# A change to a kernel

A Trainium2 kernel in raw Bass. Each change is traced through the code before it is run; then its result is given, and at the end why.

## The inputs

From the reference program:

~~~python
kernel_name = 'mk_adaln_d1_jaxref_r8_e7e124'
~~~

The reference program's inputs, by name, type and shape:

~~~text
L0_attn_hidden_states: float32 [8, 256, 128]
L0_attn_ln1_g: float32 [128]
L0_attn_ln1_b: float32 [128]
L0_attn_wq: float32 [128, 128]
L0_attn_bq: float32 [128]
L0_attn_wk: float32 [128, 128]
L0_attn_bk: float32 [128]
L0_attn_wv: float32 [128, 128]
L0_attn_bv: float32 [128]
L0_attn_wproj: float32 [128, 128]
L0_attn_bproj: float32 [128]
L0_attn_ln2_g: float32 [128]
L0_attn_ln2_b: float32 [128]
L0_attn_w1: float32 [128, 512]
L0_attn_b1: float32 [512]
L0_attn_w2: float32 [512, 128]
L0_attn_b2: float32 [128]
L0_ffn_Wg: float32 [8, 128, 128]
L0_ffn_Wu: float32 [8, 128, 128]
L0_ffn_Wd: float32 [8, 128, 128]
L0_ffn_Wr: float32 [128, 8]
L0_ffn_temperature: float32 [1]
L0_c: float32 [8, 128]
L0_wmod: float32 [128, 768]
~~~

## The kernel

This version passes the check below. Parts that the changes do not touch are left out, as marked.

~~~python
import struct
from contextlib import ExitStack
import concourse.bass as bass
from concourse import mybir
from concourse.alu_op_type import AluOpType as ALU
F32 = mybir.dt.float32
BF16 = mybir.dt.bfloat16
F32R = mybir.dt.float32r
ACT = mybir.ActivationFunctionType
AX_X = mybir.AxisListType.X
P = 128
B, S, D = 8, 256, 128
TPB = S // P
NT = B * TPB
NH, HD = 16, 8
H2 = NH // 2
WIN = 64
PAD = WIN // 4
LINE = S + 2 * PAD
TERMS = 6
DEEP = 3
ROWS = HD * TERMS
MROWS = ROWS + 2
VC = 2 * HD
FF = 4
E = 8
GT = 4
NG = NT // GT
GW = GT * P
LAG = 6
PIECES = 4
EPS = 1e-5
SCALE = float(HD) ** -0.5
CA, SA, GA, GB = range(4)
LN1G, LN1B, BQ, BK, BV, LN2G, LN2B, B1 = range(8)
ZONE_MID = 0.36787944117144233
ZONE_LOW = 0.21231792754821915
ZONE_HIGH = 0.5
TWO_ONES = struct.unpack("f", struct.pack("I", 0x3F803F80))[0]
def build(nc, x, wqkvp, w1, w2, wg, wu, wd, wr, temp, c_t, wmod, cols, rows, ident, alpha, vmask,
          earlier, out):
    ctx = ExitStack()
    def sb(name, shape, dt=F32):
        return ctx.enter_context(nc.sbuf_tensor(name, shape, dt))
    def sem(name):
        return ctx.enter_context(nc.semaphore(name))
# ... lines 47 to 50 left out
    def after(s, n):
        return (max(n, 0) if isinstance(n, int) else n) + ahead_by.get(s.name, 0)
    def apart(eng):
        eng.sem_inc(waits_met, 1)
    def ds(i, n):
        return slice(i, i + n) if isinstance(i, int) else bass.ds(i, n)
    with ctx:
# ... lines 58 to 68 left out
        col = sb("col", [P, 7 + FF])
# ... lines 70 to 104 left out
        ctxt = sb("ctxt", [P, S])
# ... lines 106 to 116 left out
        with ExitStack() as attention:
            vb = [attention.enter_context(nc.sbuf_tensor(f"vb{i}", [P, 2, NH, 2, 2, VC], F32)) for i in range(2)]
            qst = [[attention.enter_context(nc.sbuf_tensor(f"qst{i}{eo}", [P, H2, LINE], BF16)) for eo in range(2)]
                   for i in range(DEEP)]
            kst = [attention.enter_context(nc.sbuf_tensor(f"kst{i}", [P, H2, LINE], BF16)) for i in range(DEEP)]
# ... lines 122 to 127 left out
        bk = [ctx.enter_context(nc.psum_tensor(f"bank{i}", [P, 512], F32)) for i in range(8)]
        psa, psb, (psv, pst), (w0b, w1b) = bk[0:2], bk[2:4], bk[4:6], bk[6:8]
        scr = nc.dram_tensor("stack_scratch", [B, 2, TERMS, P, LINE], BF16, kind="Internal").ap()
# ... lines 131 to 136 left out
        ones_ready = sem("ones_ready")
# ... lines 138 to 145 left out
        x1t_ready = sem("x1t_ready")
        x1v_ready = sem("x1v_ready")
        qk_done, qk_ready = sem("qk_done"), sem("qk_ready")
        parts_step = sem("parts_step")
        q_written, k_written = sem("q_written"), sem("k_written")
        stack_ready = sem("stack_ready")
        v_done, v_ready = sem("v_done"), sem("v_ready")
        a_done, max_done = sem("a_done"), sem("max_done")
        mp_step = sem("mp_step")
        mt_done, mt_ready = sem("mt_done"), sem("mt_ready")
        mrow_ready = sem("mrow_ready")
        b_done, exp_done = sem("b_done"), sem("exp_done")
        pv_done = sem("pv_done")
        pvs_ready, pt_done = sem("pvs_ready"), sem("pt_done")
        norm_step = sem("norm_step")
        ctx_done, ctxt_ready = sem("ctx_done"), sem("ctxt_ready")
        proj_done, att_ready = sem("proj_done"), sem("att_ready")
# ... lines 163 to 182 left out
        ahead = [att_ready, ctxt_ready, proj_done, ctx_done, norm_step, exp_done, pv_done, pvs_ready, pt_done,
                 h2t_ready, t2_done]
# ... lines 185 to 199 left out
        def _(sp):
            def write_parts(b):
                sp.wait_ge(parts_step, after(parts_step, 3 * (b + 1)))
                for t0, n, k, src in ((0, 3, 0, parts[:, 0:1, 0, :].broadcast_to([P, 3, LINE])),
                                      (3, 2, 0, parts[:, 1:2, 0, :].broadcast_to([P, 2, LINE])),
                                      (5, 1, 0, parts[:, 2:3, 0, :]),
                                      (0, 3, 1, parts[:, :, 1, :]),
                                      (3, 2, 1, parts[:, 0:2, 1, :]),
                                      (5, 1, 1, parts[:, 0:1, 1, :])):
                    dst = scr[b, k].rearrange("t p n -> p t n")
                    sp.dma_start(dst[:, t0:t0 + n, :], src).then_inc((q_written, k_written)[k], 16)
            def read_stacks(b):
                n = b % DEEP
                if b >= DEEP:
                    sp.wait_ge(b_done, after(b_done, 8 * (b - DEEP + 1)))
                for k, stack, written in ((0, qst[n][0], q_written), (1, kst[n], k_written),
                                          (0, qst[n][1], q_written)):
                    sp.wait_ge(written, after(written, 48 * (b + 1)))
                    rows_of = scr[b, k].rearrange("t (d h) n -> (t d) h n", h=NH)
                    for r in range(2):
                        sp.dma_start(stack[64 * r:64 * r + ROWS], rows_of[:, H2 * r:H2 * r + H2, :]
                                     ).then_inc(stack_ready, 16)
            def write_mrow(b, hf):
                sp.wait_ge(mt_ready, after(mt_ready, 2 * b + hf + 1))
                for par in range(2):
                    for part in range(2):
                        r, at = 64 * par + ROWS + part, 16 * part + 8 * par
                        sp.dma_start(qst[b % DEEP][hf][r:r + 1, :, 32 * hf:32 * hf + S], mt[at:at + 8, :]
                                     ).then_inc(mrow_ready, 16)
            x_v = x.rearrange("p (t d) -> p t d", t=NT)
            sp.dma_start(xs[:, 0:2], x_v[:, 0:2]).then_inc(x_first, 16)
            sp.dma_start(cts[:], c_t).then_inc(c_loaded, 16)
            sp.dma_start(wms[:], wmod.rearrange("p (c d) -> p c d", c=6)).then_inc(c_loaded, 16)
            for dst, src in ((col, cols), (row, rows.rearrange("o (r d) -> o r d", r=2).broadcast_to([P, 2, D])),
                             (idf, ident)):
                sp.dma_start(dst[:], src).then_inc(small_loaded, 16)
            sp.dma_start(xs[:, 2:NT], x_v[:, 2:NT]).then_inc(x_rest, 16)
            sp.dma_start(wa[:], wqkvp.rearrange("p (c d) -> p c d", c=4)).then_inc(wa_loaded, 16)
            for dst, src in ((alph, alpha), (vmsk, vmask)):
                sp.dma_start(dst[:], src).then_inc(small_loaded, 16)
            write_parts(0)
            sp.wait_ge(ones_ready, after(ones_ready, 2 * DEEP))
            read_stacks(0)
            write_parts(1)
            write_mrow(0, 0)
            read_stacks(1)
            def load_late():
                for dst, src in ((w1s, w1.rearrange("p (c d) -> p c d", c=FF)),
                                 (w2s, w2.rearrange("p (c d) -> p c d", c=FF)),
                                 (wgs, wg.rearrange("p (e i) -> p e i", e=E)),
                                 (wus, wu.rearrange("p (e i) -> p e i", e=E)),
                                 (wds, wd.rearrange("p (e d) -> p e d", e=E)), (wrs, wr),
                                 (temps, temp.rearrange("(o n) -> o n", o=1).broadcast_to([P, 1])),
                                 (earl, earlier.rearrange("o e f -> o e f").broadcast_to([P, E, E]))):
                    sp.dma_start(dst[:], src).then_inc(late_loaded, 16)
            def step(b):
                write_mrow(b, 1)
                if b == 0:
                    write_parts(2)
                elif b + 2 < B:
                    read_stacks(b + 2)
                if b + 1 < B:
                    write_mrow(b + 1, 0)
                if b == 0:
                    read_stacks(2)
                if b + 3 < B:
                    write_parts(b + 3)
                if b == B - 2:
                    load_late()
            for b in range(B):
                step(b)
            out_v = out.rearrange("b (k p) d -> p (b k) d", p=P)
            with sp.Fori(0, NG) as g:
                sp.wait_ge(fin_step, after(fin_step, 2 * g + 2))
                apart(sp)
                sp.dma_start(out_v[:, ds(GT * g, GT)], fin[:]).then_inc(out_stored, 16)
            sp.wait_ge(out_stored, after(out_stored, 16 * NG))
        @block.tensor
        def _(pe):
            def keep_busy(n):
                for _ in range(n):
                    pe.matmul(psv[:, S:2 * S], ones[:, 0:P], ones[:], start=True, stop=True)
            def modulation(b, bank):
                pe.wait_ge(scb_ready, after(scb_ready, 1 if b < 2 else 2))
                pe.matmul(bank[:], scb[:, b, :], wms[:, 0:4, :], start=True, stop=True).then_inc(mod_done, 1)
            def transpose_x(b):
                pe.wait_ge(ln_dve, after(ln_dve, 14 * (b + 1)))
                for k in range(TPB):
                    m = pe.transpose(w0b[:, k * P:(k + 1) * P], x1h[:, k, :], idf[:])
                m.then_inc(xt_done, 1)
            def project_qk(b):
                n = b % 2
                pe.wait_ge(x1t_ready, after(x1t_ready, 2 * (b + 1)))
                pe.matmul(w0b[:, 0:LINE], wa[:, 0, :], x1t[n][:], start=True, stop=True)
                pe.matmul(w1b[:, 0:LINE], wa[:, 1, :], x1t[n][:], start=True, stop=True
                          ).then_inc(qk_done, 1)
            def project_v(b, eo):
                n = b % 2
                pe.wait_ge(x1v_ready, after(x1v_ready, b + 1))
                for sel in range(2):
                    j, at = 2 * eo + sel, 32 * eo + P * sel
                    m = pe.matmul(w0b[:, j * P:(j + 1) * P], x1v[n][:, at:at + P], wa[:, 2, :],
                                  start=True, stop=True)
                m.then_inc(v_done, 1)
            def spans(g):
                eo, par, sel = g // 4, g // 2 % 2, g % 2
                return par, [(half, 32 * (4 * sel + 2 * half + eo)) for half in range(2)]
            def scores_a(b, g):
                pe.wait_ge(stack_ready, after(stack_ready, 96 * (b + 1)))
                if g == 0:
                    pe.wait_ge(mt_ready, after(mt_ready, 2 * b))
                else:
                    pe.wait_ge(max_done, after(max_done, 8 * b + g - 1))
                par, halves = spans(g)
                eo, n = g // 4, b % DEEP
                rows_ = slice(64 * par, 64 * par + ROWS)
                for h2 in range(H2):
                    for half, at in halves:
                        m = pe.matmul(psa[g % 2][WIN * half:WIN * half + WIN, WIN * h2:WIN * h2 + WIN],
                                      qst[n][eo][rows_, h2, at:at + WIN], kst[n][rows_, h2, at:at + WIN],
                                      start=True, stop=True)
                m.then_inc(a_done, 1)
            def scores_b(b, g):
                pe.wait_ge(mrow_ready, after(mrow_ready, 128 * b + 64 * (g // 4 + 1)))
                if g:
                    pe.wait_ge(exp_done, after(exp_done, 8 * b + g - 1))
                par, halves = spans(g)
                bank, eo, n = psb[g % 2], g // 4, b % DEEP
                rows_ = slice(64 * par, 64 * par + MROWS)
                for h2 in range(H2):
                    for half, at in halves:
                        m = pe.matmul(bank[WIN * half:WIN * half + WIN, WIN * h2:WIN * h2 + WIN],
                                      kst[n][rows_, h2, at:at + WIN], qst[n][eo][rows_, h2, at:at + WIN],
                                      start=True, stop=True)
                m.then_inc(b_done, 1)
            def transpose_m(b, hf, bank):
                pe.wait_ge(mp_step, after(mp_step, 4 * b + 2 * hf + 2))
                for sel in range(2):
                    m = pe.transpose(bank[0:32, 64 * sel:64 * sel + 64].bitcast(BF16),
                                     mp[:, sel].rearrange("p c a h -> p (c a h)"), idb[:])
                m.then_inc(mt_done, 1)
            def probs_v(b, gp):
                n = b % 2
                pe.wait_ge(exp_done, after(exp_done, 8 * b + 2 * gp + 2))
                pe.wait_ge(v_ready, after(v_ready, 4 * (b + 1)))
                eo, par = gp // 2, gp % 2
                if par == 0:
                    pe.wait_ge(pvs_ready, after(pvs_ready, 2 * b + eo))
                for hg in range(2):
                    for sel in range(2):
                        for ct in range(4):
                            h2, at = 4 * hg + ct, S * par + P * hg + WIN * sel
                            m = pe.matmul(psv[32 * ct:32 * ct + 32, at:at + WIN],
                                          vb[n][:, eo, H2 * par + h2, sel, :, :], prob[par][:, h2, sel, :],
                                          start=True, stop=True)
                m.then_inc(pv_done, 1)
            def turn_sums(b, eo):
                pe.wait_ge(pvs_ready, after(pvs_ready, 2 * b + eo + 1))
                pe.wait_ge(norm_step, after(norm_step, 3 * (2 * b + eo)))
                for k in range(4):
                    m = pe.transpose(pst[:, k * P:(k + 1) * P], pvs[:, k, :], idf[:])
                m.then_inc(pt_done, 1)
            def gather_context(b):
                pe.wait_ge(norm_step, after(norm_step, 6 * (b + 1)))
                for eo in range(2):
                    for half in range(2):
                        at = 32 * eo + WIN * half
                        dst = w1b[:, at:at + 2 * P].rearrange("p (s q) -> p s q", s=2)[:, :, 0:WIN]
                        m = pe.matmul(dst, ctxn[:, eo, half, :], idf[:], start=(eo == half == 0), stop=True,
                                      skip_group_check=True)
                m.then_inc(ctx_done, 1)
            def project_out(b):
                pe.wait_ge(ctxt_ready, after(ctxt_ready, b + 1))
                for k in range(TPB):
                    m = pe.matmul(w1b[:, k * P:(k + 1) * P], ctxt[:, k * P:(k + 1) * P], wa[:, 3, :],
                                  start=True, stop=True)
                m.then_inc(proj_done, 1)
            def turn_tokens(g):
                pe.wait_ge(xh2_ready, after(xh2_ready, g + 1))
                if g == 0:
                    pe.wait_ge(mt_ready, after(mt_ready, 2 * B))
                elif g == 1:
                    pe.wait_ge(max_done, after(max_done, 8 * B))
                else:
                    pe.wait_ge(h2t_ready, after(h2t_ready, g - 1))
                for k in range(GT):
                    m = pe.transpose(psa[g % 2][:, k * P:(k + 1) * P], xh2[g % 2][:, k, :], idf[:])
                m.then_inc(t2_done, 1)
            def first(g, c):
                pe.wait_ge(h2t_ready, after(h2t_ready, g + 1))
                if g:
                    pe.wait_ge(gelu_done, after(gelu_done, FF * (g - 1) + c + 1))
                elif c < 2:
                    pe.wait_ge(exp_done, after(exp_done, 8 * B))
                elif c == 2:
                    pe.wait_ge(norm_step, after(norm_step, 6 * B))
                pe.matmul(bk[2 + c][:], w1s[:, c, :], h2t[:, GW * g:GW * (g + 1)], start=True, stop=True
                          ).then_inc(w1_done, 1)
# ... lines 398 to 419 left out
            modulation(7, bk[1])
            pe.wait_ge(qk_ready, after(qk_ready, 4))
            transpose_x(1)
            project_qk(1)
            pe.wait_ge(qk_ready, after(qk_ready, 8))
            project_v(0, 0)
            project_v(0, 1)
            pe.wait_ge(mod_ready, after(mod_ready, 2 * B))
            for g in range(5):
                scores_a(0, g)
            transpose_m(0, 0, w1b)
            pe.wait_ge(v_ready, after(v_ready, 4))
            transpose_x(2)
            for g in range(5, 8):
                scores_a(0, g)
            pe.wait_ge(mt_ready, after(mt_ready, 1))
            project_qk(2)
            pe.wait_ge(qk_ready, after(qk_ready, 12))
            project_v(1, 0)
            project_v(1, 1)
            keep_busy(10)
            scores_b(0, 0)
            scores_b(0, 1)
            def step(b):
                ahead, prep, values = b + 1 < B, b + 3 < B, b + 2 < B
                def a(g):
                    if ahead:
                        scores_a(b + 1, g)
                scores_b(b, 2)
                pe.wait_ge(max_done, after(max_done, 8 * (b + 1)))
                transpose_m(b, 1, psa[0])
                probs_v(b, 0)
                scores_b(b, 3)
                a(0)
                a(1)
                if prep:
                    pe.wait_ge(v_ready, after(v_ready, 4 * (b + 2)))
                    transpose_x(b + 3)
                a(2)
                if not ahead:
                    turn_tokens(0)
                probs_v(b, 1)
                if prep:
                    pe.wait_ge(att_ready, after(att_ready, b))
                    project_qk(b + 3)
                a(3)
                scores_b(b, 4)
                scores_b(b, 5)
                turn_sums(b, 0)
                a(4)
                if ahead:
                    if prep:
                        pe.wait_ge(qk_ready, after(qk_ready, 4 * (b + 4)))
                    else:
                        pe.wait_ge(att_ready, after(att_ready, b))
                    transpose_m(b + 1, 0, w1b)
                else:
                    turn_tokens(1)
                probs_v(b, 2)
                scores_b(b, 6)
                if values:
                    pe.wait_ge(v_ready, after(v_ready, 4 * (b + 2)))
                    project_v(b + 2, 0)
                a(5)
                scores_b(b, 7)
                if values:
                    project_v(b + 2, 1)
                a(6)
                if not ahead:
                    turn_tokens(2)
                probs_v(b, 3)
                if ahead:
                    scores_b(b + 1, 0)
                else:
                    pe.wait_ge(late_loaded, after(late_loaded, 128))
                    first(0, 0)
                if ahead:
                    pe.wait_ge(mt_ready, after(mt_ready, 2 * b + 3))
                else:
                    first(0, 1)
                    pe.wait_ge(att_ready, after(att_ready, b))
                a(7)
                turn_sums(b, 1)
                gather_context(b)
                if ahead:
                    scores_b(b + 1, 1)
                else:
                    first(0, 2)
                project_out(b)
            for b in range(B):
                step(b)
            def second(g, c):
                if c == 0 and g:
                    pe.wait_ge(comb_step, after(comb_step, 3 * g - 2))
                pe.wait_ge(gelu_done, after(gelu_done, FF * g + c + 1))
                for k in range(GT):
                    m = pe.matmul(bk[6][:, k * P:(k + 1) * P], gt[:, c, k * P:(k + 1) * P], w2s[:, c, :],
                                  start=(c == 0 and k == 0), stop=(c == FF - 1), skip_group_check=True)
                m.then_inc(w2_done, 1)
# ... lines 519 to 579 left out
        def _(act):
            def copy_mod(b, bank):
                act.wait_ge(mod_done, after(mod_done, b + 1))
                act.activation(modb[:, ds(b, 1), CA, :], bank[:, 0:D], ACT.Identity, bias=1.0).then_inc(mod_ready, 1)
                act.activation(modb[:, ds(b, 1), SA:, :], bank[:, D:4 * D], ACT.Copy).then_inc(mod_ready, 1)
            def copy_xt(b):
                n = b % 2
                act.wait_ge(xt_done, after(xt_done, b + 1))
                act.wait_ge(qk_done, after(qk_done, b - 1))
                act.activation(x1t[n][:, PAD:PAD + S], w0b[:, 0:S], ACT.Identity, bias=col[:, LN1B:LN1B + 1],
                               scale=col[:, LN1G:LN1G + 1]).then_inc(x1t_ready, 1)
                ends = w0b[:, 0:2 * (S - PAD)].rearrange("p (a c) -> p a c", a=2)[:, :, 0:PAD]
                pads = x1t[n][:].rearrange("p (a c) -> p a c", a=2)
                act.activation(pads[:, 0, 0:PAD], ends[:, 0, :], ACT.Identity, bias=col[:, LN1B:LN1B + 1],
                               scale=col[:, LN1G:LN1G + 1])
                act.activation(pads[:, 1, LINE // 2 - PAD:], ends[:, 1, :], ACT.Identity,
                               bias=col[:, LN1B:LN1B + 1], scale=col[:, LN1G:LN1G + 1]).then_inc(x1t_ready, 1)
            def copy_qk(b):
                act.wait_ge(qk_done, after(qk_done, b + 1))
                act.wait_ge(parts_step, after(parts_step, 3 * b))
                act.wait_ge(q_written, after(q_written, 48 * b))
                act.wait_ge(k_written, after(k_written, 48 * b))
                act.activation(qk[:, 0, :], w0b[:, 0:LINE], ACT.Identity, bias=bqs[:], scale=SCALE
                               ).then_inc(qk_ready, 1)
                act.activation(parts[:, 0, 0, :], w0b[:, 0:LINE], ACT.Identity, bias=bqs[:], scale=SCALE
                               ).then_inc(qk_ready, 1)
                act.activation(qk[:, 1, :], w1b[:, 0:LINE], ACT.Identity, bias=col[:, BK:BK + 1]
                               ).then_inc(qk_ready, 1)
                act.activation(parts[:, 0, 1, :], w1b[:, 0:LINE], ACT.Identity, bias=col[:, BK:BK + 1]
                               ).then_inc(qk_ready, 1)
            def copy_v(b):
                n = b % 2
                act.wait_ge(v_done, after(v_done, 2 * (b + 1)))
                act.wait_ge(pv_done, after(pv_done, 4 * (b - 1)))
                for eo in range(2):
                    for half in range(2):
                        p = slice(WIN * half, WIN * half + WIN)
                        src = w0b[p, 2 * P * eo:2 * P * (eo + 1)].rearrange("p (s h d) -> p s h d", s=2, d=HD)
                        dst = vb[n][p, eo, :, :, half, 0:HD].rearrange("p h s d -> p s h d")
                        act.activation(dst, src, ACT.Copy).then_inc(v_ready, 1)
            def exp(b, g):
                act.wait_ge(b_done, after(b_done, 8 * b + g + 1))
                act.wait_ge(pv_done, after(pv_done, 4 * b + g // 2 - 1))
                act.activation(prob[g // 2 % 2][:, :, g % 2, :], psb[g % 2][:].rearrange("p (h q) -> p h q", h=H2),
                               ACT.Exp).then_inc(exp_done, 1)
            def copy_pv(b, eo):
                act.wait_ge(pv_done, after(pv_done, 4 * b + 2 * eo + 2))
                act.wait_ge(pt_done, after(pt_done, 2 * b + eo))
                act.activation(pvs[:], psv[:].rearrange("p (k q) -> p k q", q=P), ACT.Copy).then_inc(pvs_ready, 1)
            def copy_h2t(g):
                act.wait_ge(t2_done, after(t2_done, g + 1))
                act.activation(h2t[:, GW * g:GW * (g + 1)], psa[g % 2][:], ACT.Identity,
                               bias=col[:, LN2B:LN2B + 1], scale=col[:, LN2G:LN2G + 1]).then_inc(h2t_ready, 1)
            act.wait_ge(c_loaded, after(c_loaded, 32))
            act.activation(sce[:, 0, :], cts[:], ACT.Exp, scale=-1.0).then_inc(sc_exp, 1)
            copy_mod(0, bk[0])
            copy_mod(1, bk[1])
            act.wait_ge(modt_done, after(modt_done, 1))
            act.activation(modt[:, 0, :], w0b[:, 0:B], ACT.Copy).then_inc(modt_ready, 1)
            act.activation(modt[:, 1, :], w0b[:, B:2 * B], ACT.Identity, bias=1.0).then_inc(modt_ready, 1)
            for b in range(2, 5):
                copy_mod(b, bk[b])
# ... lines 642 to 646 left out
            copy_mod(5, bk[5])
            copy_mod(6, bk[0])
            copy_xt(1)
            copy_qk(1)
            copy_mod(7, bk[1])
            copy_v(0)
            copy_xt(2)
            copy_qk(2)
            copy_v(1)
            exp(0, 0)
            exp(0, 1)
            def step(b):
                ahead, prep = b + 1 < B, b + 3 < B
                exp(b, 2)
                exp(b, 3)
                if prep:
                    copy_xt(b + 3)
                if not ahead:
                    copy_h2t(0)
                copy_pv(b, 0)
                if prep:
                    copy_qk(b + 3)
                exp(b, 4)
                exp(b, 5)
                if not ahead:
                    copy_h2t(1)
                exp(b, 6)
                exp(b, 7)
                copy_pv(b, 1)
                if not ahead:
                    copy_h2t(2)
                if ahead:
                    exp(b + 1, 0)
                act.wait_ge(ctx_done, after(ctx_done, b + 1))
                act.wait_ge(proj_done, after(proj_done, b))
                act.activation(ctxt[:], w1b[:, PAD:PAD + S], ACT.Identity, bias=col[:, BV:BV + 1]
                               ).then_inc(ctxt_ready, 1)
                if ahead:
                    exp(b + 1, 1)
                if b + 2 < B:
                    copy_v(b + 2)
            for b in range(B):
                step(b)
            def copy_h3t(g, bank):
                act.wait_ge(t3_done, after(t3_done, g + 1))
                for j in range(2):
                    b = 2 * g + j
                    for dst in (h3t[:, S * b:S * (b + 1)], h3part[:, S * b:S * (b + 1)]):
                        act.activation(dst, bank[:, S * j:S * (j + 1)], ACT.Identity, bias=modt[:, 0, b:b + 1],
                                       scale=modt[:, 1, b:b + 1]).then_inc(h3t_ready, 1)
            def weight_part(i):
                w, e = i // 2, E // 2 * (i % 2)
                act.activation(wpart[:, w, e:e + E // 2, :], (wgs, wus)[w][:, e:e + E // 2, :],
                               ACT.Copy).then_inc(wpart_ready, 1)
            def silu(u, e):
                act.wait_ge(gate_done, after(gate_done, u + 1))
# ... lines 703 to 721 left out
            def routing_exps(part, j):
                tiles = slice(*ROUTED[part])
                act.wait_ge(rt_step, after(rt_step, RT_ALL * part + (RT_DIST if j else 1)))
                for dst, factor in ((2, -1.0 / 0.1), (3, -1.0 / 0.3)) if j else ((1, -1.0),):
                    act.activation(rt[dst][:, tiles], rt[0][:, tiles], ACT.Exp, scale=factor).then_inc(rt_exp, 1)
# ... lines 727 to 744 left out
        def _(pool):
# ... lines 746 to 752 left out
            def norm_x(b):
                pool.wait_ge(ln_dve, after(ln_dve, 14 * b + 7))
                pool.wait_ge(mod_ready, after(mod_ready, 2 * (b + 1)))
                pool.tensor_tensor(h1[:], xh[:], modb[:, ds(b, 1), CA, :].broadcast_to([P, TPB, D]), ALU.mult
                                   ).then_inc(ln_pool, 1)
                pool.wait_ge(ln_pool, after(ln_pool, 5 * b + 2))
                pool.tensor_tensor(h1[:], h1[:], modb[:, ds(b, 1), SA, :].broadcast_to([P, TPB, D]), ALU.add
                                   ).then_inc(ln_pool, 1)
                pool.wait_ge(ln_pool, after(ln_pool, 5 * b + 3))
                pool.tensor_tensor(res[:, ds(TPB * b, TPB), :], h1[:], two(row[:, 0, :]), ALU.add
                                   ).then_inc(ln_pool, 1)
            def second_root_x(b):
                pool.wait_ge(ln_dve, after(ln_dve, 14 * b + 12))
                root(rs[:, 0:TPB], ve[:, 0:TPB], TPB, ln_pool)
            def root_tokens(g):
                pool.wait_ge(ln2_step, after(ln2_step, 9 * (g + 1)))
                root(rs[:, 0:GT], ve[:, 0:GT], GT, ln2_root)
            def copy_x1v(b):
                n = b % 2
                pool.wait_ge(x1t_ready, after(x1t_ready, 2 * (b + 1)))
                pool.wait_ge(v_done, after(v_done, 2 * (b - 1)))
                pool.tensor_copy(x1v[n][:, PAD:PAD + S], x1t[n][:, PAD:PAD + S]).then_inc(x1v_ready, 1)
            def cut_m(b, hf):
                pool.wait_ge(max_done, after(max_done, 8 * b + 4 * hf + 4))
                pool.wait_ge(mt_done, after(mt_done, 2 * b + hf))
                src = nm[:, 4 * hf:4 * hf + 4, :].rearrange("p (a s) h -> p s a h", a=2)
                high, low = mp[:, :, 0], mp[:, :, 1]
                pool.tensor_copy(high, src).then_inc(mp_step, 1)
                pool.wait_ge(mp_step, after(mp_step, 4 * b + 2 * hf + 1))
                pool.tensor_tensor(low, src, high, ALU.subtract).then_inc(mp_step, 1)
# ... lines 783 to 807 left out
            def step(b):
                group = group_normed(b)
                if b + 4 < B:
                    first_root_x(b + 4)
                if b + 1 < B:
                    cut_m(b + 1, 0)
                if group is not None:
                    root_tokens(group)
                if b + 3 < B:
                    copy_x1v(b + 3)
                if b + 4 < B:
                    norm_x(b + 4)
                    second_root_x(b + 4)
                if b + 1 < B:
                    cut_m(b + 1, 1)
            for b in range(B):
                step(b)
            def token_rest(g):
                pool.wait_ge(h3t_ready, after(h3t_ready, 4 * (g + 1)))
                tokens = slice(GW * g, GW * (g + 1))
                pool.tensor_tensor(h3rest[:, tokens], h3t[:, tokens], h3part[:, tokens].bitcast(F32), ALU.subtract
                                   ).then_inc(h3rest_ready, 1)
# ... lines 830 to 862 left out
        def _(dve):
# ... lines 864 to 873 left out
            def ln_a(b):
                stats(lambda k: xs[:, ds(TPB * b + k, 1), :], ln_dve, 14 * b, TPB, st, mv, ve[:, 0:TPB])
            def ln_b(b):
                dve.wait_ge(ln_pool, after(ln_pool, 5 * b + 1))
                for k in range(TPB):
                    standard(xh[:, k, :], xs[:, ds(TPB * b + k, 1), :], mv[:, k, 0:1], rs[:, k:k + 1]
                             ).then_inc(ln_dve, 1)
            def ln_c(b):
                dve.wait_ge(ln_dve, after(ln_dve, 14 * b + 7))
                dve.wait_ge(ln_pool, after(ln_pool, 5 * b + 3))
                stats(lambda k: h1[:, k, :], ln_dve, 14 * b + 7, TPB, st, mv, ve[:, 0:TPB])
            def ln_d(b):
                dve.wait_ge(ln_pool, after(ln_pool, 5 * b + 5))
                dve.wait_ge(xt_done, after(xt_done, b))
                for k in range(TPB):
                    standard(x1h[:, k, :], h1[:, k, :], mv[:, k, 0:1], rs[:, k:k + 1]).then_inc(ln_dve, 1)
            def spread_sc(b0, n):
                dve.tensor_copy(scb[:, b0:b0 + n, :],
                                sce[:, 3, b0:b0 + n].rearrange("p (b o) -> p b o", o=1).broadcast_to([P, n, P])
                                ).then_inc(scb_ready, 1)
            def cut_qk(b, half):
                if half == 0:
                    dve.wait_ge(qk_ready, after(qk_ready, 4 * (b + 1)))
                    dve.tensor_tensor(qkr[:], qk[:], parts[:, 0], ALU.subtract).then_inc(parts_step, 1)
                else:
                    dve.wait_ge(parts_step, after(parts_step, 3 * b + 1))
                    dve.tensor_copy(parts[:, 1], qkr[:]).then_inc(parts_step, 1)
                    dve.wait_ge(parts_step, after(parts_step, 3 * b + 2))
                    dve.tensor_tensor(parts[:, 2], qkr[:], parts[:, 1], ALU.subtract).then_inc(parts_step, 1)
# ... lines 903 to 907 left out
            def copy_mt(b, hf):
                dve.wait_ge(mt_done, after(mt_done, 2 * b + hf + 1))
                dve.wait_ge(mrow_ready, after(mrow_ready, 64 * (2 * b + hf)))
                dve.tensor_copy(mt[:], (psa[0] if hf else w1b)[0:32, 0:128].bitcast(BF16)).then_inc(mt_ready, 1)
            def normalise(b, eo):
                dve.wait_ge(pt_done, after(pt_done, 2 * b + eo + 1))
                base = 6 * b + 3 * eo
                sums = pst[:].rearrange("p (h f v) -> p h f v", h=NH, v=VC)
                dve.wait_ge(norm_step, after(norm_step, base))
                dve.reciprocal(rsum[:], sums[:, :, :, HD]).then_inc(norm_step, 1)
                dve.wait_ge(norm_step, after(norm_step, base + 1))
                dve.tensor_tensor(fac[:], rsum[:], alph[:, eo:eo + 1, :].broadcast_to([P, NH, 2]), ALU.mult
                                  ).then_inc(norm_step, 1)
                dve.wait_ge(norm_step, after(norm_step, base + 2))
                dve.wait_ge(ctx_done, after(ctx_done, b))
                dst = ctxn[:, eo, :, :].rearrange("p f (h d) -> p h f d", d=HD)
                f = fac[:].rearrange("p h (f o) -> p h f o", o=1)
                dve.tensor_tensor(dst, sums[:, :, :, 0:HD], f.broadcast_to([P, NH, 2, HD]), ALU.mult
                                  ).then_inc(norm_step, 1)
            def attention_out(b):
                dve.wait_ge(proj_done, after(proj_done, b + 1))
                dve.wait_ge(ln_pool, after(ln_pool, 5 * b + 4))
                tiles = res[:, ds(TPB * b, TPB), :]
                dve.tensor_tensor(tiles, w1b[:, 0:S].rearrange("p (k d) -> p k d", k=TPB), tiles, ALU.add
                                  ).then_inc(att_ready, 1)
            def ln2_stats(g):
                dve.wait_ge(att_ready, after(att_ready, 2 * (g + 1)))
                stats(lambda k: res[:, GT * g + k, :], ln2_step, 9 * g, GT, st, mv, ve[:, 0:GT])
            def normed_tokens(g):
                dve.wait_ge(ln2_root, after(ln2_root, g + 1))
                dve.wait_ge(t2_done, after(t2_done, g - 1))
                for k in range(GT):
                    t = GT * g + k
                    m = standard(xh2[g % 2][:, k, :], res[:, t, :], mv[:, k, 0:1], rs[:, k:k + 1])
                m.then_inc(xh2_ready, 1)
            def gate(c):
                dve.wait_ge(mod_ready, after(mod_ready, 2 * B))
                g_v, step_ = modb[:, :, c, :], 4 * (c - GA)
                size = rc[0][:].rearrange("p t e f -> p (t e f)").rearrange("p (b d) -> p b d", b=B)
                dve.scalar_tensor_tensor(out=size, in0=g_v, scalar=-1.0, in1=g_v, op0=ALU.mult, op1=ALU.max
                                         ).then_inc(gate_step, 1)
                dve.wait_ge(gate_step, after(gate_step, step_ + 1))
                dve.tensor_scalar(size, size, 0.25, None, ALU.max).then_inc(gate_step, 1)
                dve.tensor_scalar(g_v, g_v, 0.0, 2.0, ALU.is_ge, ALU.mult).then_inc(gate_step, 1)
                dve.wait_ge(gate_step, after(gate_step, step_ + 3))
                dve.scalar_tensor_tensor(out=g_v, in0=g_v, scalar=1.0, in1=size, op0=ALU.subtract, op1=ALU.mult
                                         ).then_inc(gate_step, 1)
                dve.wait_ge(gate_step, after(gate_step, step_ + 4))
            for n in range(DEEP):
                for par in range(2):
                    dve.memset(kst[n][64 * par + 32:64 * par + 64].bitcast(F32), TWO_ONES).then_inc(ones_ready, 1)
            dve.wait_ge(sc_exp, after(sc_exp, 1))
            dve.tensor_scalar(sce[:, 1, :], sce[:, 0, :], 1.0, None, ALU.add).then_inc(sc_step, 1)
            dve.wait_ge(sc_step, after(sc_step, 1))
            dve.reciprocal(sce[:, 2, :], sce[:, 1, :]).then_inc(sc_step, 1)
            dve.wait_ge(sc_step, after(sc_step, 2))
            dve.tensor_tensor(sce[:, 3, :], sce[:, 2, :], cts[:], ALU.mult).then_inc(sc_step, 1)
            dve.wait_ge(sc_step, after(sc_step, 3))
# ... lines 966 to 972 left out
            dve.tensor_copy(idb[:], idf[:]).then_inc(consts, 1)
            dve.tensor_scalar(bqs[:], col[:, BQ:BQ + 1], SCALE, None, ALU.mult).then_inc(consts, 1)
            ln_c(0)
            dve.wait_ge(consts_pool, after(consts_pool, 5))
# ... lines 977 to 1007 left out
            def step(b):
                ahead, prep, norm, group = b + 1 < B, b + 3 < B, b + 4 < B, group_normed(b)
                def maxima_next(g):
                    if ahead:
                        maxima(b + 1, g)
                copy_mt(b, 1)
                maxima_next(0)
                maxima_next(1)
                if norm:
                    ln_a(b + 4)
                maxima_next(2)
                maxima_next(3)
                if group is not None:
                    ln2_stats(group)
                normalise(b, 0)
                if norm:
                    ln_b(b + 4)
                if prep:
                    cut_qk(b + 3, 0)
                if ahead:
                    copy_mt(b + 1, 0)
                if prep:
                    cut_qk(b + 3, 1)
                if group is not None:
                    normed_tokens(group)
                maxima_next(4)
                if not ahead:
                    gate(GA)
                if norm:
                    ln_c(b + 4)
                maxima_next(5)
                maxima_next(6)
                maxima_next(7)
                normalise(b, 1)
                if norm:
                    ln_d(b + 4)
                attention_out(b)
                if not ahead:
                    ln2_stats(NG - 1)
            for b in range(B):
                step(b)
            normed_tokens(NG - 1)
            gate(GB)
            def combine(g):
                dve.wait_ge(w2_done, after(w2_done, FF * (g + 1)))
                dve.wait_ge(resb_ready, after(resb_ready, g + 1))
                tiles = xs[:, GT * g:GT * (g + 1), :]
                dve.tensor_tensor(comb[:], bk[6][:].rearrange("p (k d) -> p k d", k=GT), resb[:], ALU.add
                                  ).then_inc(comb_step, 1)
                dve.wait_ge(comb_step, after(comb_step, 3 * g + 1))
                ga = modb[:, 2 * g:2 * g + 2, GA:GA + 1, :].broadcast_to([P, 2, TPB, D])
                comb_v = comb[:].rearrange("p (b k) d -> p b k d", b=2)
                dve.tensor_tensor(comb_v, comb_v, ga, ALU.mult).then_inc(comb_step, 1)
                dve.wait_ge(comb_step, after(comb_step, 3 * g + 2))
                dve.tensor_tensor(tiles, tiles, comb[:], ALU.add).then_inc(comb_step, 1)
                dve.wait_ge(comb_step, after(comb_step, 3 * g + 3))
# ... lines 1064 to 1205 left out
    first = E * (NG - 1)
# ... lines 1207 to 1210 left out
CATCH_UP = (0, 1, 3, 4, 6, 7, 9, 11, LAG + E)
ROUTED = ((0, NT // 2), (NT // 2, NT))
RT_DIST = 6
RT_ALL = 27
FIRST_ROUTING = (9, 10, 11, 12, 13, 15, 20, 24)
SECOND_ROUTING = {13: range(1, 2), 14: range(2, 5), 15: range(5, 8), 16: range(8, 11), 17: range(11, 13),
                  18: range(13, 16), 19: range(16, 20), 20: range(20, 24), 21: range(24, 28)}
def kernel(**inputs):
# ... lines 1219 to 1227 left out
        for eo in range(2):
# ... lines 1229 to 1256 left out
    args = [nc.dram_tensor(k, v.shape, mybir.dt.from_np(v.dtype), kind="ExternalInput").ap()
            for k, v in arrays.items()]
    args.append(nc.dram_tensor("out_x", (B, S, D), F32, kind="ExternalOutput").ap())
# ... lines 1260 to 1262 left out
~~~

## The check

Each version is built for the chip and then run in the instruction-level simulator with its race detector on. The run must end, and the outputs must be finite and agree with the reference within bounds. A version can fail by a data race, a semaphore race, a deadlock, NaN or inf, wrong values, a read of memory that it has not written, or a refusal by the build. The simulator fills memory that was never written with NaN and refuses most reads of bytes that still belong to an earlier tile.

## Change 1, to the kernel above

~~~diff
--- before.py
+++ after.py
@@ -149,6 +149,7 @@
         parts_step = sem("parts_step")
         q_written, k_written = sem("q_written"), sem("k_written")
         stack_ready = sem("stack_ready")
+        odd_ready = sem("odd_ready")
         v_done, v_ready = sem("v_done"), sem("v_ready")
         a_done, max_done = sem("a_done"), sem("max_done")
         mp_step = sem("mp_step")
@@ -212,8 +213,7 @@
                 n = b % DEEP
                 if b >= DEEP:
                     sp.wait_ge(b_done, after(b_done, 8 * (b - DEEP + 1)))
-                for k, stack, written in ((0, qst[n][0], q_written), (1, kst[n], k_written),
-                                          (0, qst[n][1], q_written)):
+                for k, stack, written in ((0, qst[n][0], q_written), (1, kst[n], k_written)):
                     sp.wait_ge(written, after(written, 48 * (b + 1)))
                     rows_of = scr[b, k].rearrange("t (d h) n -> (t d) h n", h=NH)
                     for r in range(2):
@@ -238,7 +238,7 @@
             for dst, src in ((alph, alpha), (vmsk, vmask)):
                 sp.dma_start(dst[:], src).then_inc(small_loaded, 16)
             write_parts(0)
-            sp.wait_ge(ones_ready, after(ones_ready, 2 * DEEP))
+            sp.wait_ge(ones_ready, after(ones_ready, 3 * DEEP))
             read_stacks(0)
             write_parts(1)
             write_mrow(0, 0)
@@ -254,16 +254,12 @@
                     sp.dma_start(dst[:], src).then_inc(late_loaded, 16)
             def step(b):
                 write_mrow(b, 1)
-                if b == 0:
-                    write_parts(2)
-                elif b + 2 < B:
-                    read_stacks(b + 2)
+                if b + 2 < B:
+                    write_parts(b + 2)
                 if b + 1 < B:
                     write_mrow(b + 1, 0)
-                if b == 0:
-                    read_stacks(2)
-                if b + 3 < B:
-                    write_parts(b + 3)
+                if b + 2 < B:
+                    read_stacks(b + 2)
                 if b == B - 2:
                     load_late()
             for b in range(B):
@@ -305,11 +301,13 @@
                 eo, par, sel = g // 4, g // 2 % 2, g % 2
                 return par, [(half, 32 * (4 * sel + 2 * half + eo)) for half in range(2)]
             def scores_a(b, g):
-                pe.wait_ge(stack_ready, after(stack_ready, 96 * (b + 1)))
                 if g == 0:
+                    pe.wait_ge(stack_ready, after(stack_ready, 64 * (b + 1)))
                     pe.wait_ge(mt_ready, after(mt_ready, 2 * b))
                 else:
                     pe.wait_ge(max_done, after(max_done, 8 * b + g - 1))
+                if g == 4:
+                    pe.wait_ge(odd_ready, after(odd_ready, 2 * (b + 1)))
                 par, halves = spans(g)
                 eo, n = g // 4, b % DEEP
                 rows_ = slice(64 * par, 64 * par + ROWS)
@@ -320,7 +318,8 @@
                                       start=True, stop=True)
                 m.then_inc(a_done, 1)
             def scores_b(b, g):
-                pe.wait_ge(mrow_ready, after(mrow_ready, 128 * b + 64 * (g // 4 + 1)))
+                if g % 4 == 0:
+                    pe.wait_ge(mrow_ready, after(mrow_ready, 128 * b + 64 * (g // 4 + 1)))
                 if g:
                     pe.wait_ge(exp_done, after(exp_done, 8 * b + g - 1))
                 par, halves = spans(g)
@@ -341,7 +340,8 @@
             def probs_v(b, gp):
                 n = b % 2
                 pe.wait_ge(exp_done, after(exp_done, 8 * b + 2 * gp + 2))
-                pe.wait_ge(v_ready, after(v_ready, 4 * (b + 1)))
+                if gp == 0:
+                    pe.wait_ge(v_ready, after(v_ready, 4 * (b + 1)))
                 eo, par = gp // 2, gp % 2
                 if par == 0:
                     pe.wait_ge(pvs_ready, after(pvs_ready, 2 * b + eo))
@@ -432,16 +432,13 @@
             transpose_x(2)
             for g in range(5, 8):
                 scores_a(0, g)
+            keep_busy(6)
+            scores_b(0, 0)
+            scores_b(0, 1)
             pe.wait_ge(mt_ready, after(mt_ready, 1))
             project_qk(2)
-            pe.wait_ge(qk_ready, after(qk_ready, 12))
-            project_v(1, 0)
-            project_v(1, 1)
-            keep_busy(10)
-            scores_b(0, 0)
-            scores_b(0, 1)
             def step(b):
-                ahead, prep, values = b + 1 < B, b + 3 < B, b + 2 < B
+                ahead, prep = b + 1 < B, b + 3 < B
                 def a(g):
                     if ahead:
                         scores_a(b + 1, g)
@@ -451,39 +448,42 @@
                 probs_v(b, 0)
                 scores_b(b, 3)
                 a(0)
+                if b + 2 < B:
+                    pe.wait_ge(qk_ready, after(qk_ready, 4 * (b + 3)))
+                if b:
+                    gather_context(b - 1)
+                if ahead:
+                    project_v(b + 1, 0)
+                    project_v(b + 1, 1)
+                else:
+                    turn_tokens(0)
                 a(1)
+                probs_v(b, 1)
+                if b:
+                    project_out(b - 1)
+                scores_b(b, 4)
+                a(2)
+                scores_b(b, 5)
+                a(3)
+                turn_sums(b, 0)
+                if ahead:
+                    keep_busy(3)
                 if prep:
                     pe.wait_ge(v_ready, after(v_ready, 4 * (b + 2)))
                     transpose_x(b + 3)
-                a(2)
-                if not ahead:
-                    turn_tokens(0)
-                probs_v(b, 1)
-                if prep:
-                    pe.wait_ge(att_ready, after(att_ready, b))
-                    project_qk(b + 3)
-                a(3)
-                scores_b(b, 4)
-                scores_b(b, 5)
-                turn_sums(b, 0)
                 a(4)
+                pe.wait_ge(att_ready, after(att_ready, b))
                 if ahead:
-                    if prep:
-                        pe.wait_ge(qk_ready, after(qk_ready, 4 * (b + 4)))
-                    else:
-                        pe.wait_ge(att_ready, after(att_ready, b))
                     transpose_m(b + 1, 0, w1b)
                 else:
                     turn_tokens(1)
                 probs_v(b, 2)
                 scores_b(b, 6)
-                if values:
-                    pe.wait_ge(v_ready, after(v_ready, 4 * (b + 2)))
-                    project_v(b + 2, 0)
                 a(5)
+                if prep:
+                    pe.wait_ge(mt_ready, after(mt_ready, 2 * b + 3))
+                    project_qk(b + 3)
                 scores_b(b, 7)
-                if values:
-                    project_v(b + 2, 1)
                 a(6)
                 if not ahead:
                     turn_tokens(2)
@@ -493,21 +493,18 @@
                 else:
                     pe.wait_ge(late_loaded, after(late_loaded, 128))
                     first(0, 0)
+                a(7)
+                turn_sums(b, 1)
                 if ahead:
-                    pe.wait_ge(mt_ready, after(mt_ready, 2 * b + 3))
+                    keep_busy(3)
+                    scores_b(b + 1, 1)
                 else:
                     first(0, 1)
-                    pe.wait_ge(att_ready, after(att_ready, b))
-                a(7)
-                turn_sums(b, 1)
-                gather_context(b)
-                if ahead:
-                    scores_b(b + 1, 1)
-                else:
-                    first(0, 2)
-                project_out(b)
             for b in range(B):
                 step(b)
+            gather_context(B - 1)
+            first(0, 2)
+            project_out(B - 1)
             def second(g, c):
                 if c == 0 and g:
                     pe.wait_ge(comb_step, after(comb_step, 3 * g - 2))
@@ -622,6 +619,16 @@
                 act.wait_ge(pv_done, after(pv_done, 4 * b + g // 2 - 1))
                 act.activation(prob[g // 2 % 2][:, :, g % 2, :], psb[g % 2][:].rearrange("p (h q) -> p h q", h=H2),
                                ACT.Exp).then_inc(exp_done, 1)
+            def copy_odd(b, half):
+                act.wait_ge(stack_ready, after(stack_ready, 64 * (b + 1)))
+                heads = slice(H2 // 2 * half, H2 // 2 * (half + 1))
+                even, odd = [qst[b % DEEP][eo][0:64 + ROWS, heads, LINE - S:LINE] for eo in range(2)]
+                act.activation(odd, even, ACT.Copy).then_inc(odd_ready, 1)
+            def copy_ctxt(b):
+                act.wait_ge(ctx_done, after(ctx_done, b + 1))
+                act.wait_ge(proj_done, after(proj_done, b))
+                act.activation(ctxt[:], w1b[:, PAD:PAD + S], ACT.Identity, bias=col[:, BV:BV + 1]
+                               ).then_inc(ctxt_ready, 1)
             def copy_pv(b, eo):
                 act.wait_ge(pv_done, after(pv_done, 4 * b + 2 * eo + 2))
                 act.wait_ge(pt_done, after(pt_done, 2 * b + eo))
@@ -650,24 +657,30 @@
             copy_qk(1)
             copy_mod(7, bk[1])
             copy_v(0)
+            copy_odd(0, 0)
+            copy_odd(0, 1)
             copy_xt(2)
-            copy_qk(2)
-            copy_v(1)
             exp(0, 0)
             exp(0, 1)
+            copy_qk(2)
             def step(b):
                 ahead, prep = b + 1 < B, b + 3 < B
                 exp(b, 2)
+                if b:
+                    copy_ctxt(b - 1)
                 exp(b, 3)
-                if prep:
-                    copy_xt(b + 3)
                 if not ahead:
                     copy_h2t(0)
                 copy_pv(b, 0)
+                if ahead:
+                    copy_odd(b + 1, 0)
+                exp(b, 4)
+                if ahead:
+                    copy_v(b + 1)
+                    copy_odd(b + 1, 1)
+                exp(b, 5)
                 if prep:
-                    copy_qk(b + 3)
-                exp(b, 4)
-                exp(b, 5)
+                    copy_xt(b + 3)
                 if not ahead:
                     copy_h2t(1)
                 exp(b, 6)
@@ -675,18 +688,14 @@
                 copy_pv(b, 1)
                 if not ahead:
                     copy_h2t(2)
-                if ahead:
+                else:
                     exp(b + 1, 0)
-                act.wait_ge(ctx_done, after(ctx_done, b + 1))
-                act.wait_ge(proj_done, after(proj_done, b))
-                act.activation(ctxt[:], w1b[:, PAD:PAD + S], ACT.Identity, bias=col[:, BV:BV + 1]
-                               ).then_inc(ctxt_ready, 1)
-                if ahead:
                     exp(b + 1, 1)
-                if b + 2 < B:
-                    copy_v(b + 2)
+                if prep:
+                    copy_qk(b + 3)
             for b in range(B):
                 step(b)
+            copy_ctxt(B - 1)
             def copy_h3t(g, bank):
                 act.wait_ge(t3_done, after(t3_done, g + 1))
                 for j in range(2):
@@ -813,13 +822,13 @@
                     cut_m(b + 1, 0)
                 if group is not None:
                     root_tokens(group)
-                if b + 3 < B:
-                    copy_x1v(b + 3)
                 if b + 4 < B:
                     norm_x(b + 4)
                     second_root_x(b + 4)
                 if b + 1 < B:
                     cut_m(b + 1, 1)
+                if b + 3 < B:
+                    copy_x1v(b + 3)
             for b in range(B):
                 step(b)
             def token_rest(g):
@@ -956,6 +965,7 @@
             for n in range(DEEP):
                 for par in range(2):
                     dve.memset(kst[n][64 * par + 32:64 * par + 64].bitcast(F32), TWO_ONES).then_inc(ones_ready, 1)
+                dve.memset(qst[n][0][32:64].bitcast(F32), 0.0).then_inc(ones_ready, 1)
             dve.wait_ge(sc_exp, after(sc_exp, 1))
             dve.tensor_scalar(sce[:, 1, :], sce[:, 0, :], 1.0, None, ALU.add).then_inc(sc_step, 1)
             dve.wait_ge(sc_step, after(sc_step, 1))
@@ -1013,39 +1023,39 @@
                 copy_mt(b, 1)
                 maxima_next(0)
                 maxima_next(1)
+                if b:
+                    attention_out(b - 1)
                 if norm:
                     ln_a(b + 4)
-                maxima_next(2)
-                maxima_next(3)
                 if group is not None:
                     ln2_stats(group)
-                normalise(b, 0)
+                maxima_next(2)
                 if norm:
                     ln_b(b + 4)
-                if prep:
-                    cut_qk(b + 3, 0)
+                maxima_next(3)
+                normalise(b, 0)
                 if ahead:
                     copy_mt(b + 1, 0)
-                if prep:
-                    cut_qk(b + 3, 1)
+                maxima_next(4)
                 if group is not None:
                     normed_tokens(group)
-                maxima_next(4)
+                maxima_next(5)
                 if not ahead:
                     gate(GA)
                 if norm:
                     ln_c(b + 4)
-                maxima_next(5)
                 maxima_next(6)
                 maxima_next(7)
                 normalise(b, 1)
                 if norm:
                     ln_d(b + 4)
-                attention_out(b)
-                if not ahead:
-                    ln2_stats(NG - 1)
+                if prep:
+                    cut_qk(b + 3, 0)
+                    cut_qk(b + 3, 1)
             for b in range(B):
                 step(b)
+            attention_out(B - 1)
+            ln2_stats(NG - 1)
             normed_tokens(NG - 1)
             gate(GB)
             def combine(g):
~~~

### Trace

1. The diff in order.
 - New semaphore `odd_ready`.
 - SP: `read_stacks` issues 4 DMAs, not 6, and leaves out `qst[n][1]`. The `ones_ready` target becomes `3 * DEEP`. SP step order is now mrow(b,1), parts(b+2), mrow(b+1,0), stacks(b+2).
 - PE: `stack_ready` is waited on only at g=0 with 64(b+1), `odd_ready` at g=4, `mrow_ready` at g%4==0, `v_ready` at gp==0. `project_v(b+1)`, `gather_context(b-1)` and `project_out(b-1)` move into step b. `project_qk(b+3)` moves later, and `keep_busy` enters the steps (bank `psv`).
 - ACT: adds `copy_odd` and `copy_ctxt`; reorders `copy_v`, `copy_xt`, `copy_qk`.
 - Pool: `copy_x1v` goes last in the step.
 - DVE: adds a memset of `qst[n][0][32:64]`; moves `attention_out`, `ln2_stats`, `cut_qk`.

2. Does `copy_odd` read or leave unwritten bytes? LINE is 288, so it copies columns 32:288 of partitions 0:112. DMA fills rows 0:48 and 64:112. The memset covers rows 32:64 in all columns, and SP waits `ones_ready` 9 (6 + 3 increments) before the first stack. Odd spans start at 32(4sel+2half+1), so they cover 32..288, exactly the copied range. Start partition 0 and a bf16 SBUF-to-SBUF Copy are ordinary for ScalarE. It computes in FP32 internally, so bf16 values survive. Initialisation and values are sound.

3. Does the mask-row DMA race with that copy? `write_mrow(b,0)` writes even rows 48,49 while `copy_odd(b)` reads partitions 0:112. Those overlap. `scores_a(b,0..3)` do not wait for the copy. The DMA needs `mt_ready` 2b+1, hence `transpose_m(b,0)`. On PE that follows `scores_a(b,4)` in the prologue and follows `a(4)` in a step. The line `pe.wait_ge(odd_ready, after(odd_ready, 2 * (b + 1)))` therefore precedes it. `write_mrow(b,1)` into odd rows 48,49 needs all eight maxima, so it also follows the copy. Ordered both ways.

4. Slot reuse, b=3, slot 0: SP waits `b_done` 8 before stacks(3), and `copy_odd(3,·)` waits `stack_ready` 256. Readers of odd slot 0 and its old mask rows (through PE's `mrow_ready` wait) are behind that chain. Rows 48,49 hold old finite values when copied, and the new mask DMA replaces them.

5. Can increments of two stacks meet one wait? Each stack gives 64. `read_stacks(1)` follows `write_mrow(0,0)`, whose `mt_ready` 1 implies stack 0 complete. In a step, `read_stacks(b+2)` follows `write_mrow(b+1,0)`, which implies stack b+1 complete and both its copies done. For `mrow_ready`, `copy_mt` waits for 64(2b+hf) before releasing the next four DMAs, so the sets never overlap. `q_written`/`k_written`: `write_parts(b)` needs `copy_qk(b)`, which waits 48b. No wait can be met by the wrong set.

6. Bank `w0b`. Prologue: transpose_x(2), qk(2). Step 0: wait `qk_ready` 12, v(1), then `v_ready` 8 before transpose_x(3), then `x1t_ready` 8 before qk(3). Step 5 waits `qk_ready` 32 and writes v(6). Step 6 has no `qk_ready` wait before v(7); is v(6) read by then? `probs_v(6,0)` waits `v_ready` 28, which covers `copy_v(6)`. That closes the tail.

7. Bank `w1b`. Step b: k data of b+2 is released by `qk_ready` 4(b+3); then gather(b-1); `ctxt_ready` b before `project_out`; `att_ready` b before `transpose_m(b+1,0)`; `mt_ready` 2b+3 before qk(b+3). For b=5 and 6 the `mt_ready` wait is absent. Gather(5) in step 6 would overwrite mask data of `transpose_m(6,0)`, but `scores_b(6,0)` in step 5 waits `mrow_ready` 832, whose DMA follows `copy_mt(6,0)`. The same holds for gather(6) in step 7. Gather(7) follows the `att_ready` 7 wait of step 7.

8. `keep_busy(3)` writes `psv[:, 256:512]`. It follows `turn_sums(b,0)` or `turn_sums(b,1)`, which wait `pvs_ready` 2b+1 or 2b+2, so ScalarE has finished with the bank. The next `probs_v` with par = 1 overwrites with start=True. The prologue call comes after the `mod_ready` 16 wait.

9. Input buffers. `copy_xt(b+3)` overwrites the `x1t` slot of b+1; Pool's `copy_x1v(b+1)` must have read it. transpose_x(b+3) waits `v_ready` 4(b+2), behind project_v(b+1), behind `x1v_ready` b+2. `copy_x1v(b+3)` waits `v_done` 2(b+2), the v projection of step b. `copy_v(b+1)` waits `pv_done` 4b before reusing `vb`.

10. Prologue deadlock? `copy_qk(2)` now follows exp(0,1), which needs scores_b(0,1), mrow(0,0) and `mt_ready` 1. Some DVE prologue lines are left out; the old PE order already needed `mt_ready` 1 before qk(2), so the unseen order cannot place cut_qk(2) ahead of copy_mt(0,0) in a version that ran. `copy_odd(0)` needs stack 0 and `copy_v(0)`, both already issued without it. No cycle appears.

11. Middle step, b=2. PE: a(0), wait `qk_ready` 20 (`copy_qk(4)` ends ACT step 1), gather(1), v(3), a(1), probs_v(2,1) after exp(2,3), project_out(1). ACT holds exp(2,3) behind copy_ctxt(1), whose gather is already issued. DVE does maxima 0 and 1, then attention_out(1); a(2) needs only maxima 1. ln_b(6) before maxima 3 needs `first_root_x(6)`, first in Pool's step. a(4) needs `copy_odd(3,1)`: ACT reaches it after copy_pv(2,0), exp(2,4) and copy_v(3), all fed by earlier PE work. qk(5) needs copy_xt(5), after exp(2,5), fed by scores_b(2,5). `copy_qk(5)` needs write_parts(4), which follows mrow(2,1) and cut_qk(4) from DVE step 1. Progress holds.

12. Last step. gather(6) precedes exp(7,3); turn_tokens(0) needs `mt_ready` 16, given by DVE's first action; project_out(6) then feeds attention_out(6), and PE waits `att_ready` 7 later. turn_tokens(2) needs xh2 group 2, whose `t2_done` 1 is already issued. After the loop: gather(7), first(0,2), project_out(7), matched by copy_ctxt(7) and attention_out(7).

13. `ln2_stats(group)` now runs after attention_out(b-1) of the same step, so `att_ready` is b there, as before. ln_a, ln2_stats, ln_b keep their relative order around `mv`. `ctxn` is guarded by `ctx_done` b and `ctxt` by `proj_done` b-1. `maxima` internals are left out; its calls keep their order.

14. No fault follows from the printed lines. The riskiest access is `copy_odd` reading rows 48,49 beside the mask DMA, closed by the `odd_ready` wait ahead of `transpose_m(b,0)`. Residual doubt lies in the unseen prologue and `maxima`. The forecast is a pass.

Verdict before the run: it passes the check (chance of passing: 82 in 100).

### Result

The version passed the check. It also gave the right result on a Trainium2 chip.

## Why change 1 passed

A near version failed with a data race:

~~~text
PsumBankConflict: PSUM bank conflict (core 0): PE WRITE(bank7) and the earlier Activation READ(bank7) both use PSUM bank 7, partitions 0-31, and nothing orders them: the earlier instruction is Activation instruction #71 and engine PE is only synchronized with Activation instructions through #67.
Prior Instruction I-4287 : ACT Activation out=[dt.bfloat16@parts_set+288:[[1728, 128], [1, 288]]] in=[dt.float32@bank7_set:[[512, 128], [1, 288]], dt.float32@col_set+3:[[11, 128], [1, 1]], 1, 0] func=ActivationFunctionType.Identity  update:S[qk_ready]++1
[cut]
~~~

From that version to this one:

~~~diff
--- before.py
+++ after.py
@@ -447,11 +447,11 @@
                 transpose_m(b, 1, psa[0])
                 probs_v(b, 0)
+                scores_b(b, 3)
+                a(0)
+                if b + 2 < B:
+                    pe.wait_ge(qk_ready, after(qk_ready, 4 * (b + 3)))
                 if b:
                     gather_context(b - 1)
-                scores_b(b, 3)
-                a(0)
                 if ahead:
-                    if b + 2 < B:
-                        pe.wait_ge(qk_ready, after(qk_ready, 4 * (b + 3)))
                     project_v(b + 1, 0)
                     project_v(b + 1, 1)
~~~

The easiest place to break is the start of a PE step, where `gather_context(b - 1)` writes `w1b`, which is `bk[7]`. ScalarE reads K from the same bank at the end of the preceding step, in `copy_qk(b + 2)`. This version keeps `pe.wait_ge(qk_ready, after(qk_ready, 4 * (b + 3)))` ahead of the gather. Each `copy_qk` makes four increments, so the target means that all four of its reads are complete.

The near version gathered first and waited only before `project_v`. Its message names the pair: a PE write of bank7 against an ACT Identity of 288 columns with bias `col_set+3` (`BK`), that is, the last read in `copy_qk`, into `parts[:, 0, 1, :]`. PE was synchronized only through Activation #67. The likely source is `probs_v(b, 0)`, whose `exp_done` wait of 8b+2 covers `exp(b, 1)`, issued just before the four copies: 67 + 4 = 71. `norm_step` did not help either, because `normalise(b-1, 1)` precedes `cut_qk(b+2, 0)` on DVE.

The deciding rule is the message's: two engines sharing a PSUM bank and partitions must be ordered. The Trainium skill's PSUM page says that on hardware such an overlap raises `PSUM_COLLISION`. The near version on a chip: not run.

The trace in hindsight. Step 7 decided it: it puts "k data of b+2 is released by `qk_ready` 4(b+3)" ahead of the gather, which is the order that the near version lacked. Step 14 ranked the `copy_odd` overlap as riskiest, while the near run broke in `w1b`.

Step 11 is false in "a(2) needs only maxima 1". For b=2, `scores_a(3, 2)` waits `max_done` 25, the first increment of batch 3, so index 0 under the trace's own naming, at one increment per `maxima` call. The conclusion of progress is unaffected.

Steps 10 and 13 touch left-out prologue lines and `maxima`; step 12 relies on the unprinted `group_normed`. The simulator result settles the doubts there about deadlock and races, and the separate chip run shows the right result there.

To carry over. When work that writes a shared PSUM bank moves to an earlier or later point in an engine's stream, check that the wait covering the last reader of that bank on another engine comes before the write, and not only before the next writer of a sibling bank.
